# A change to a kernel

A Trainium2 kernel in raw Bass. Each change is traced through the code before it is run; then its result is given, and at the end why.

## The inputs

From the reference program:

~~~python
kernel_name = 'mk_flamingo_gated_d2_seqx_r8_1e4a97'
~~~

The reference program's inputs, by name, type and shape:

~~~text
x: float32 [16, 256, 128]
ctx_1024: float32 [16, 64, 128]
mask_BxS2_if1: int32 [16, 64]
mask_BxS2_ik0: int32 [16, 64]
g_xattn: float32 [2]
g_ffn: float32 [2]
L0_xattn_Wq: float32 [128, 128]
L0_xattn_Wk: float32 [128, 128]
L0_xattn_Wv: float32 [128, 128]
L0_xattn_Wo: float32 [128, 128]
L0_ffn_wqkv: float32 [2, 128, 1536]
L0_ffn_q_scale: float32 [2, 64]
L0_ffn_k_scale: float32 [2, 64]
L0_ffn_wo: float32 [2, 512, 128]
L0_ffn_ln_g: float32 [2, 128]
L0_ffn_ln_b: float32 [2, 128]
L0_ffn_w1: float32 [2, 128, 682]
L0_ffn_b1: float32 [2, 682]
L0_ffn_w2: float32 [2, 341, 128]
L0_ffn_b2: float32 [2, 128]
L1_xattn_Wq: float32 [128, 128]
L1_xattn_bq: float32 [128]
L1_xattn_Wk: float32 [128, 128]
L1_xattn_bk: float32 [128]
L1_xattn_Wv: float32 [128, 128]
L1_xattn_bv: float32 [128]
L1_xattn_Wfc: float32 [128, 128]
L1_xattn_bfc: float32 [128]
L1_ffn_router_w: float32 [8, 128]
L1_ffn_w1: float32 [128, 1536]
L1_ffn_w2: float32 [1536, 128]
~~~

## The kernel

This version passes the check below. Parts that the changes do not touch are left out, as marked.

~~~python
from contextlib import ExitStack
import numpy as np
import concourse.bass as bass
from concourse import mybir
F32 = mybir.dt.float32
F32R = mybir.dt.float32r
BF16 = mybir.dt.bfloat16
I32 = mybir.dt.int32
U32 = mybir.dt.uint32
ALU = mybir.AluOpType
ACT = mybir.ActivationFunctionType
AX_X = mybir.AxisListType.X
P = 128
D = 128
B, S, SC = 16, 256, 64
T = B * S // P
# ... lines 17 to 23 stand in the diff
QK_SCALE = 8
HID = 341
HCH = [128, 128, 85]
# ... lines 27 to 29 left out
UNROLL = 4
AWAY = -2.0e38
PADDED = -1.0e38
def position_tables():
    f = np.float32
    half = np.arange(0, LD, 2, dtype=f)
# ... lines 36 to 43 left out
    cos, sin = np.cos(fr).astype(f), np.sin(fr).astype(f)
    sgn = np.concatenate([-np.ones(LD // 2, f), np.ones(LD // 2, f)])
    c = np.stack([cos * sc * f(QK_SCALE), cos / sc], 1)
    s = np.stack([sin * sc * sgn * f(QK_SCALE), sin / sc * sgn], 1)
    lay = lambda a: a.reshape(UPS, P, 2, LD).transpose(1, 0, 2, 3).reshape(P, -1).astype(f)
    return lay(c), lay(s)
def constants():
    f = np.float32
    p = np.arange(P)
    cos, sin = position_tables()
# ... lines 54 to 60 stand in the diff
    for u in range(UPS):
        for x in range(2):
            w = 2 * u + x
            for slot, kw in enumerate(local_keys(w)):
                off = (kw - w) * WIN if kw is not None else None
                rel = None if off is None else k[None, :] + off - q[:, None]
                bad = np.ones((P, WIN), bool) if rel is None else (rel > 0) | (rel < -WIN)
                m[:, u, x, slot] = np.where(bad, AWAY, 0)
    causal = np.where(k[None, :] > p[:, None], AWAY, 0).astype(f)
    c16 = np.concatenate([np.eye(P, dtype=f), causal, causal, m.reshape(P, -1)], 1)
# ... lines 71 to 73 left out
def after(eng, sem, count):
    if count > 0:
        eng.wait_ge(sem, count)
def settle(eng, totals):
    for sem, count in totals:
        eng.wait_ge(sem, count)
class Shared:
    def __init__(self, nc, a, out, ctx):
        self.nc, self.a, self.out, self.ctx = nc, a, out, ctx
# ... lines 83 to 89 stand in the diff
        self.own = c32[:, P:P + 4]
        self.halves = c32[:, P + 4:P + 6]
        self.iota = c32[:, P + 6:P + 6 + E]
        o, nt = P + 6 + E, UPS * 2 * LD
        self.cos_t, self.sin_t = c32[:, o:o + nt], c32[:, o + nt:o + 2 * nt]
        self.ident16 = c16[:, 0:P]
        self.causal = c16[0:WIN, P:2 * P]
        self.lmask = c16[:, 2 * P:].rearrange("p (u n) -> p u n", u=UPS)
        self.small = sb("small", 64)
        small = self.small
        self.neg_half, self.one = small[:, 0:1], small[:, 1:2]
        self.tg, self.graw = small[:, 2:6], small[:, 6:10]
        self.bq, self.bk = small[:, 10:11], small[:, 11:12]
        self.wq = [sb(f"wq{l}", D) for l in range(2)]
# ... lines 104 to 119 stand in the diff
        return self.ctx.enter_context(self.nc.semaphore(name))
def tok(t, n):
    return t[:, D * n:D * n + D]
def col(v):
    return v.rearrange("(p o) -> p o", o=1)
class Phase:
# ... lines 126 to 129 left out
    def sb(self, label, cols, dt=F32, rows=P):
        return self.mem.enter_context(self.g.nc.sbuf_tensor(f"{self.name}{self.l}_{label}", [rows, cols], dt))
    def many(self, label, n, cols, dt=F32):
        return [self.sb(f"{label}{i}", cols, dt) for i in range(n)]
    def bank(self, label, n=1):
        return self.mem.enter_context(self.g.nc.psum_tensor(f"{self.name}{self.l}_{label}", [P, 512 * n], F32))
# ... lines 136 to 148 left out
def load_mlp_weights(sp, g, l):
    a, bias = g.a, g.a["L0_ffn_b1"][l]
# ... lines 151 to 164 left out
class Norm:
    def __init__(self, g, name):
        self.g = g
        self.s_st, self.s_rs, self.s_nm = (g.sem(f"{name}_{i}") for i in ("stats", "rstd", "norm"))
    def stats(self, v, k, t, src):
        after(v, self.s_nm, k - 1)
        v.bn_stats(t[:, 0:6], src).then_inc(self.s_st, 1)
        v.wait_ge(self.s_st, 2 * k + 1)
        v.bn_aggr(t[:, 6:8], t[:, 0:6]).then_inc(self.s_st, 1)
    def rstd(self, g, k, t):
        g.wait_ge(self.s_st, 2 * k + 2)
        after(g, self.s_nm, k - 1)
        g.tensor_scalar(t[:, 8:9], t[:, 7:8], 1e-5, None, ALU.add).then_inc(self.s_rs, 1)
        g.wait_ge(self.s_rs, 2 * k + 1)
        g.tensor_tensor(t[:, 9:10], t[:, 8:9], self.g.neg_half, ALU.pow).then_inc(self.s_rs, 1)
    def norm(self, v, k, t, dst, src):
        v.wait_ge(self.s_rs, 2 * k + 2)
        v.tensor_scalar(dst, src, t[:, 6:7], t[:, 9:10], ALU.subtract, ALU.mult).then_inc(self.s_nm, 1)
    def totals(self, k):
        return [(self.s_st, 2 * k), (self.s_rs, 2 * k), (self.s_nm, k)]
# ... lines 185 to 204 stand in the diff
    def sync(self, sp):
        g, a = self.g, self.g.a
        for h in range(2):
            sp.dma_start(self.seqs(self.ctx2T)[:, :, h, :], a["ctxT"].rearrange("p (b k) -> p b k", k=SC)).then_inc(self.s_w, 16)
        sp.dma_start(self.maski[0][:, :], a["mask_BxS2_if1"].rearrange("b s -> (b s)").partition_broadcast(P))\
            .then_inc(self.s_mask, 16)
        sp.dma_start(g.bv[:, :], a["L1_xattn_bv"].partition_broadcast(P)).then_inc(self.s_mask, 16)
        sp.wait_ge(self.s_mask, self.n_mask)
# ... lines 213 to 218 stand in the diff
            act.dma_start(self.wv[:, D * l:D * l + D], a[f"L{l}_xattn_WvT"]).then_inc(self.s_w, 16)
        for l in range(2):
            act.dma_start(g.wk[l][:, :], a[f"L{l}_xattn_WkT"]).then_inc(self.s_w, 16)
        act.dma_start(self.maski[1][:, :], a["mask_BxS2_ik0"].rearrange("b s -> (b s)").partition_broadcast(P))\
            .then_inc(self.s_mask, 16)
# ... lines 224 to 239 stand in the diff
        g = self.g
        pe.wait_ge(self.s_w, self.n_w)
        for n in range(B):
            after(pe, self.s_ve, 2 * (n - 3))
            pe.matmul(self.ps_v[n % 4][:, 0:2 * D], self.ctx2T[:, P * n:P * n + P], self.wv[:, :], start=True, stop=True)\
                .then_inc(self.s_vp, 1)
            if n == 3:
                for l in range(2):
                    for i in range(2):
                        m = pe.matmul(self.ps_k[l][:, 512 * i:512 * i + 512].rearrange("p (b k) -> p b k", k=SC), g.wk[l][:, :],
                                      self.seqs(self.ctx2T)[:, B // 2 * i:B // 2 * i + B // 2, 0, :], start=True, stop=True)
                    m.then_inc(self.s_k, 1)
    def vector(self, v):
        g = self.g
        v.wait_ge(self.s_mask, self.n_mask)
        for n in range(B):
            v.wait_ge(self.s_vp, n + 1)
            v.tensor_copy(tok(g.vall[0], n), self.ps_v[n % 4][:, 0:D]).then_inc(self.s_ve, 1)
            v.tensor_tensor(tok(g.vall[1], n), self.ps_v[n % 4][:, D:2 * D], g.bv[:, :], ALU.add).then_inc(self.s_ve, 1)
# ... lines 259 to 304 stand in the diff
        self.ps_x, self.ps_o, self.ps_d, self.ps_w = (self.bank(f"ps{i}") for i in range(4))
# ... lines 306 to 368 stand in the diff
                              start=False, stop=True)
        m.then_inc(self.s_s, 1)
# ... lines 371 to 388 stand in the diff
            m = pe.matmul(self.ps_o[32 * j:32 * j + 32, S * half:S * half + S], self.vblk[b % 2][:, at:at + 32],
                          self.eT[2 * (b % 2) + half][:, S * j:S * j + S], start=True, stop=True)
# ... lines 391 to 400 stand in the diff
            after(pe, self.s_on, 2 * k)
            for t in range(2):
# ... lines 403 to 409 stand in the diff
            pe.wait_ge(self.s_e, 2 * k + 2)
            after(pe, self.s_oc, k)
# ... lines 412 to 445 stand in the diff
            after(pe, self.s_up, k)
# ... lines 447 to 461 stand in the diff
            for t in range(2):
                m = pe.matmul(self.ps_w[:, D * t:D * t + D], self.onT[b % 2][:, P * t:P * t + P], g.wo[l][:, :], start=True, stop=True)
            m.then_inc(self.s_w, 1)
    def scalar_begin(self, act, l):
        pass
    def exponentials(self, act, l, b, half):
        k = B * l + b
        act.wait_ge(self.s_t, 2 * k + half + 1)
        after(act, self.s_o, k - 1)
# ... lines 471 to 516 stand in the diff
            act.wait_ge(self.s_up, b + 1)
            for t in range(2):
                act.activation(tok(g.y, 2 * b + t), tok(g.x, 2 * b + t), ACT.Identity, bias=st[:, 20 + t:21 + t],
                               scale=st[:, 18 + t:19 + t]).then_inc(self.s_yn, 1)
    def statistics(self, v, signal, k, st, src):
        for t in range(2):
            v.bn_stats(st[:, 6 * t:6 * t + 6], src[:, D * t:D * t + D]).then_inc(signal, 1)
        v.wait_ge(signal, 4 * k + 2)
# ... lines 525 to 533 stand in the diff
        if t == 0:
            after(v, self.s_m, k - 1)
        v.tensor_reduce(self.mx[b % 2][:, XH * t:XH * t + XH], self.ps_s[:, :].rearrange("p (h k) -> p h k", k=SC), AX_X, ALU.max,
# ... lines 537 to 543 stand in the diff
            if l:
# ... lines 545 to 554 stand in the diff
            after(v, self.s_nt, k - 1)
            pairs = self.ps_d[:, :].rearrange("p (r c) -> p r c", c=32)
            inv = self.inv[b % 2][:, :].rearrange("p (r e) -> p r e", e=2)
            v.reciprocal(inv, pairs[:, :, 16:18]).then_inc(self.s_on, 1)
            v.wait_ge(self.s_on, 2 * k + 1)
            v.tensor_tensor(self.on[b % 2][:, :].rearrange("p (r e d) -> p r e d", e=2, d=XD),
                            pairs[:, :, 0:16].rearrange("p r (e d) -> p r e d", e=2),
                            inv.unsqueeze(3).broadcast_to([P, XH, 2, XD]), ALU.mult).then_inc(self.s_on, 1)
        b = s
        if 0 <= b < B:
# ... lines 565 to 574 stand in the diff
            self.statistics(v, self.s_yst, b, self.yst[b % 2], g.x[:, S * b:S * b + S])
        b = s
        if 0 <= b < B:
            k, st = B * l + b, self.st[b % 2]
            v.wait_ge(self.s_rs, 2 * k + 2)
            after(v, self.s_x, k - 1)
            for t in range(2):
                v.tensor_scalar(self.h[b % 2][:, P * t:P * t + P], tok(g.x, 2 * b + t), st[:, 12 + 2 * t:13 + 2 * t],
                                st[:, 18 + t:19 + t], ALU.subtract, ALU.mult).then_inc(self.s_nm, 1)
        b = s - 1
# ... lines 585 to 592 stand in the diff
            else:
# ... lines 594 to 613 stand in the diff
        p.tensor_tensor(st[:, 18:20], st[:, 16:18], self.g.neg_half.broadcast_to([P, 2]), ALU.pow).then_inc(signal, 1)
    def gpsimd(self, p, l, s):
        g = self.g
        b = s
        if 0 <= b < B:
# ... lines 619 to 633 stand in the diff
            p.wait_ge(self.s_yst, 4 * b + 4)
            after(p, self.s_yn, 2 * (b - 1))
            self.root(p, self.s_yrs, b, 4, st)
# ... lines 637 to 657 stand in the diff
            p.wait_ge(self.s_kb, min(k + 4, B * l + B))
            if not l:
                after(p, self.s_yrs, 4 * (b - 4))
            for e in range(2):
                src = g.vall[l][SC * e:SC * e + SC, D * b:D * b + D].rearrange("p (r e d) -> p r e d", e=2, d=XD)[:, :, e, :]
                dst = self.vblk[b % 2][SC * e:SC * e + SC, :].rearrange("p (r c) -> p r c", c=32)
                after(p, self.s_vb, 2 * k + e)
                p.tensor_copy(dst[:, :, XD * e:XD * e + XD], src).then_inc(self.s_vb, 1)
def load_shifted(sp, h, s_d, src, n, k):
    r = n % UNROLL
    sp.dma_start(h[r][:, 0:64], src[:, D * n:D * n + 64]).then_inc(s_d[r], 16)
    sp.dma_start(h[r][1:P, 64:D], src[0:P - 1, D * n + 64:D * n + D]).then_inc(s_d[r], 16)
    if n % 2:
        sp.dma_start(h[r][0:1, 64:D], src[P - 1:P, D * n - 64:D * n]).then_inc(s_d[r], 16)
def landed(k):
    return (48 if k % 2 else 32) * (k // UNROLL + 1)
class Local(Phase):
    def __init__(self, g, first=None):
        super().__init__(g, "a")
        self.signals = first.signals if first else [g.sem(f"a_{i}") for i in (
# ... lines 678 to 682 left out
        self.s_d = first.s_d if first else [g.sem(f"a_d{i}") for i in range(UNROLL)]
        self.s_vx = first.s_vx if first else [g.sem(f"a_vx{i}") for i in range(2)]
# ... lines 685 to 689 left out
        self.hT, self.hTr = self.many("hT", UNROLL, D, F32R), self.many("hTr", UNROLL, D, F32R)
# ... lines 691 to 695 left out
        self.kTr = self.many("kTr", 2, LP * S)
        self.vt, self.vx = self.many("vt", UNROLL, INNER), self.many("vx", 2, INNER)
        self.e, self.eT = self.many("e", 2, LP * 2 * P), self.many("eT", 2, LP * 2 * P)
        self.oT = self.many("oT", 2, INNER)
        self.ps_qk, self.ps_s, self.ps_t = self.bank("ps_qk", 2), self.bank("ps_s", 2), self.bank("ps_t", 2)
        self.ps_a, self.ps_b = self.bank("ps_a"), self.bank("ps_b")
        self.close()
    def totals(self, l):
        k = T * (l + 1)
        done = [(self.s_tab, 4 * (l + 1)), (self.s_z, 4 * (l + 1)), (self.s_wh, l + 1), (self.s_wr, l + 1), (self.s_qk, 2 * k),
# ... lines 706 to 717 left out
    def project_h(self, pe, dst, n, lo):
        h, hr = self.hT[n % UNROLL], self.hTr[n % UNROLL]
# ... lines 720 to 722 left out
    def tensor(self, pe, l):
        g, ps_s, ps_t, ps_a, ps_b = self.g, self.ps_s, self.ps_t, self.ps_a, self.ps_b
        pe.wait_ge(self.s_wh, l + 1)
        pe.wait_ge(self.s_wr, l + 1)
        for s in range(T + 8):
            n = s - 5
            if 0 <= n < T:
# ... lines 730 to 733 left out
                for i in range(2):
                    pe.matmul(ps_s[:, 512 * i:512 * i + 512], g.ident16, g.lmask[:, u, :].unsqueeze(1).broadcast_to([P, 2, 2 * P]),
                              start=True, stop=False)
                    for c in range(4):
                        pair, x = 2 * i + c // 2, c % 2
                        at = P * (2 * pair + x)
                        ky = self.kTr[b % 2][:, S * pair:S * pair + S].rearrange("p (w k) -> p w k", k=WIN)
                        own, other = local_keys(2 * u + x)
# ... lines 742 to 768 left out
            if 0 <= n < T:
# ... lines 770 to 776 left out
                for pair in range(LP):
                    for x in range(2):
                        vv = self.vx[b % 2] if 2 * u + x == 2 else self.vt[n % UNROLL]
                        at = P * (2 * pair + x)
# ... lines 781 to 819 left out
    def scalar(self, act, l):
# ... lines 821 to 823 left out
        for s in range(T + 6):
# ... lines 825 to 837 left out
            if 0 <= n < T:
# ... lines 839 to 841 left out
                for i in range(2 * LP):
                    act.activation(self.e[n % 2][:, P * i:P * i + P], self.ps_s[:, P * i:P * i + P], ACT.Exp,
                                   bias=stat[:, i:i + 1], accum_out=stat[:, 8 + i:9 + i]).then_inc(self.s_e, 1)
# ... lines 845 to 878 left out
    def vector(self, v, l):
        g, ps_s, ps_t, ps_qk = self.g, self.ps_s, self.ps_t, self.ps_qk
# ... lines 881 to 891 left out
        for s in range(T + 8):
# ... lines 893 to 924 left out
            if 0 <= n < T:
# ... lines 926 to 928 left out
                for e in range(2):
                    dst = self.qbd[n % 2][LD * e:LD * e + LD, :].rearrange("p (r e q) -> p r e q", e=2, q=WIN)[:, :, e, :]
# ... lines 931 to 937 left out
            if 0 <= n < T:
# ... lines 939 to 942 left out
                for i in range(2):
                    v.wait_ge(self.s_sq, 2 * k + i + 1)
                    at = slice(INNER * i, INNER * i + INNER)
# ... lines 946 to 986 left out
class Mlp(Phase):
    def __init__(self, g, first=None):
# ... lines 989 to 991 left out
        self.s_z, self.s_t, self.s_hc, self.s_g, self.s_a, self.s_y, self.s_yc, self.s_gl, self.s_ac, self.s_up = self.signals
# ... lines 993 to 996 left out
        self.h, self.hn, self.hT = self.many("h", UNROLL, D), self.many("hn", 2, D), self.many("hT", 2, D)
        self.st = self.many("st", 2, 16)
        self.gl, self.act, self.yo = self.many("gl", 2, 3 * P), self.many("act", 2, 3 * P), self.many("yo", 2, D)
        self.ps_x, self.ps_y = [self.bank(f"ps_x{i}") for i in range(2)], [self.bank(f"ps_y{i}") for i in range(2)]
        self.ps_a, self.ps_g = [self.bank(f"ps_a{i}") for i in range(2)], [self.bank(f"ps_g{i}") for i in range(2)]
        self.close()
    def totals(self, l):
        k = T * (l + 1)
        done = [(self.s_z, 4 * (l + 1)), (self.s_gl, 3 * k), (self.s_ac, 3 * k)] + ([(self.s_up, T)] if l else [])
# ... lines 1006 to 1048 left out
    def scalar(self, act, l):
        g = self.g
        act.wait_ge(g.s_mw, g.n_mw * (l + 1))
        for s in range(T + 5):
# ... lines 1053 to 1061 left out
            if 0 <= n < T:
# ... lines 1063 to 1065 left out
                for c, w in enumerate(HCH):
                    act.activation(self.gl[u][0:w, P * c:P * c + P], self.ps_g[u][0:w, P * c:P * c + P], ACT.Gelu,
                                   bias=g.vec[0:w, 5 + c:6 + c]).then_inc(self.s_gl, 1)
    def vector(self, v, l):
# ... lines 1070 to 1072 left out
        for s in range(T + 9):
            n = s - 6
            if 0 <= n < T:
# ... lines 1076 to 1079 left out
                for c, w in enumerate(HCH):
                    at = slice(P * c, P * c + P)
# ... lines 1082 to 1093 left out
            if 0 <= n < T:
# ... lines 1095 to 1097 left out
                dst = self.yo[n % 2][:, :] if l else tok(g.y, n)
# ... lines 1099 to 1119 left out
        self.h, self.hT, self.st = self.many("h", 2, D), self.many("hT", 2, D), self.many("st", 2, 16)
# ... lines 1121 to 1123 left out
        self.ps_y, self.ps_x, self.ps_r = self.bank("ps_y", 2), self.bank("ps_x"), self.bank("ps_r")
# ... lines 1125 to 1394 left out
~~~

## The check

Each version is built for the chip and then run in the instruction-level simulator with its race detector on. The run must end, and the outputs must be finite and agree with the reference within bounds. A version can fail by a data race, a semaphore race, a deadlock, NaN or inf, wrong values, a read of memory that it has not written, or a refusal by the build. The simulator fills memory that was never written with NaN and refuses most reads of bytes that still belong to an earlier tile. The race detector takes semaphore waits and drains, with what follows from them, as order. Queue order serves between TensorE's matmuls and transposes, except in the row-tile case below; on another engine it does not order a compute instruction's write after an earlier compute instruction's read, whatever the distance. It also counts as data races, when nothing orders them, two engines on one PSUM bank and 32-partition quadrant, reads included; two matmuls from different row tiles of one tiling mode into one bank and quadrant; and two Pool instructions in which different Q7 cores both read or both write the same 16 partitions, the cores being counted from each operand's start partition. A wait on an engine's compute instruction covers its earlier compute instructions. Most reads of SBUF or PSUM bytes last written under another tensor's name are refused, padding included.

## Change 1, to the kernel above

~~~diff
--- before.py
+++ after.py
@@ -17,7 +17,7 @@
 UPS = S // P
 XH, XD = 16, 8
 XG = XH // 4
-RING = 4
+RING, STACKS = 4, 5
 LH, LD, WIN = 8, 64, 64
 LP = LH // 2
 INNER = LH * LD
@@ -54,7 +54,8 @@
     own = ((p[:, None] % 32 // XD == np.arange(4)[None, :]) | (p[:, None] == 96)).astype(f)
     half = (p[:, None] // SC == np.arange(2)[None, :]).astype(f)
     iota = np.broadcast_to(np.arange(E, dtype=f), (P, E))
-    c32 = np.concatenate([np.eye(P, dtype=f), own, half, iota, cos, sin], 1)
+    heads = np.concatenate([np.repeat(np.eye(XH, dtype=f), SC, 1), np.ones((XH, XH * SC), f)]).reshape(P, -1)
+    c32 = np.concatenate([np.eye(P, dtype=f), own, half, iota, cos, sin, heads], 1)
     q = p % WIN
     m = np.zeros((P, UPS, 2, 2, WIN), f)
     k = np.arange(WIN)
@@ -83,7 +84,8 @@
         def sb(name, cols, dt=F32, rows=P):
             return ctx.enter_context(nc.sbuf_tensor(name, [rows, cols], dt))
         self.x, self.y, self.y2 = sb("x", T * D), sb("y", T * D), sb("y2", T * D)
-        self.c32 = sb("c32", a["c32"].shape[1])
+        self.n32 = a["c32"].shape[1] - 2 * P
+        self.c32 = sb("c32", self.n32)
         self.c16 = sb("c16", a["c16"].shape[1], BF16)
         c32, c16 = self.c32, self.c16
         self.ident = c32[:, 0:P]
@@ -104,16 +106,17 @@
         self.wk = [sb(f"wk{l}", D) for l in range(2)]
         self.wo = [sb(f"wo{l}", D) for l in range(2)]
         self.bv = sb("bv", D)
-        self.kT = [sb(f"kT{l}", B * SC) for l in range(2)]
         self.vall = [sb(f"vall{l}", B * D) for l in range(2)]
-        self.padrow = [sb(f"padrow{l}", B * SC, F32, 1) for l in range(2)]
         self.bfcr, self.bfc = sb("bfcr", D), sb("bfc", D)
         self.wqkv, self.lwo = sb("wqkv", 3 * INNER), sb("lwo", LP * D)
         self.scl = sb("scl", 4 * LD)
         self.mw1, self.mw2 = sb("mw1", 2 * HID), sb("mw2", 3 * D)
         self.vec = sb("vec", 8)
         self.w1, self.w2, self.rw = sb("w1", CH * P), sb("w2", CH * D), sb("rw", E)
-        self.xq = [nc.dram_tensor(f"x_q{i}", (P, 2 * S), F32).ap() for i in range(RING)]
+        self.xq = [nc.dram_tensor(f"x_q{i}", (P, 2 * S), F32).ap() for i in range(STACKS)]
+        self.xk = [nc.dram_tensor(f"x_k{l}", (2 * P + 1, B * SC), F32).ap() for l in range(2)]
+        self.xc = nc.dram_tensor("x_c", (2 * XH, B * SC), F32).ap()
+        self.s_xk, self.n_xk = ctx.enter_context(nc.semaphore("xk")), 16 * 7
         self.s_aw, self.s_mw, self.s_ew = (ctx.enter_context(nc.semaphore(i)) for i in ("aw", "mw", "ew"))
         self.n_aw, self.n_mw = 16 * 8, 16 * 13
     def sem(self, name):
@@ -185,20 +188,23 @@
 class Setup(Phase):
     def __init__(self, g):
         super().__init__(g, "c")
-        self.s_w, self.s_mask, self.s_load, self.s_clear, self.s_tanh, self.s_c16, self.s_k, self.s_ks, self.s_md, \
-            self.s_vp, self.s_ve = (g.sem(f"c_{i}") for i in ("w", "mask", "load", "clear", "tanh", "c16", "k", "ks", "md",
-                                                               "vp", "ve"))
+        self.s_w, self.s_mask, self.s_load, self.s_clear, self.s_tanh, self.s_c16, self.s_k, self.s_kh, self.s_md, \
+            self.s_vp, self.s_ve, self.s_kr, self.s_hd, self.s_hr = (g.sem(f"c_{i}") for i in ("w", "mask", "load", "clear", "tanh", "c16", "k", "kh", "md",
+                                                               "vp", "ve", "kr", "hd", "hr"))
         self.room()
         self.c16f = self.sb("c16f", g.a["c16"].shape[1])
         self.ctx2T = self.sb("ctx2T", B * P)
         self.wv = self.sb("wv", 2 * D)
         self.maski, self.maskf = self.many("maski", 2, B * SC, I32), self.many("maskf", 2, B * SC)
+        self.kTh, self.kTr, self.kT = self.many("kTh", 2, B * SC, F32R), self.many("kTr", 2, B * SC), self.sb("kT", B * SC)
+        self.padrow = [self.sb(f"padrow{l}", B * SC, F32, 1) for l in range(2)]
+        self.headf, self.head = self.sb("headf", XH * SC, F32, 2 * XH), self.sb("head", XH * SC, F32R, 2 * XH)
         self.ps_k, self.ps_v = [self.bank(f"ps_k{l}", 2) for l in range(2)], [self.bank(f"ps_v{i}") for i in range(4)]
         self.close()
         self.n_w, self.n_mask, self.n_load = 16 * 6, 16 * 4, 16 * 11
     def totals(self):
         return [(self.s_w, self.n_w), (self.s_mask, self.n_mask), (self.s_load, self.n_load), (self.s_clear, 2),
-                (self.s_tanh, 1), (self.s_c16, 1), (self.s_k, 2), (self.s_ks, 2), (self.s_md, 7), (self.s_vp, B),
+                (self.s_tanh, 1), (self.s_c16, 1), (self.s_k, 2), (self.s_kh, 2), (self.s_kr, 2), (self.s_hd, 16), (self.s_hr, 1), (self.g.s_xk, self.g.n_xk), (self.s_md, 8), (self.s_vp, B),
                 (self.s_ve, 2 * B)]
     def seqs(self, t):
         return t[:, :].rearrange("p (b h k) -> p b h k", h=2, k=SC)
@@ -213,6 +219,16 @@
         sp.dma_start(g.x[:, :].rearrange("p (t d) -> p t d", d=D), a["x"].rearrange("b (u p) d -> p (b u) d", p=P))\
             .then_inc(self.s_load, 16)
         sp.dma_start(g.bq, col(a["L1_xattn_bq"])).then_inc(self.s_load, 16)
+        sp.dma_start(self.headf[:, :], a["c32"][:, g.n32:].rearrange("(h a) c -> h a c", h=2 * XH)).then_inc(self.s_hd, 16)
+        for l in range(2):
+            sp.wait_ge(self.s_kh, l + 1)
+            sp.dma_start(g.xk[l][0:P, :], self.kTh[l][:, :].bitcast(F32)).then_inc(g.s_xk, 16)
+            sp.wait_ge(self.s_md, 2 * l + 2)
+            sp.dma_start(g.xk[l][2 * P:2 * P + 1, :], self.padrow[l][:, :]).then_inc(g.s_xk, 16)
+            sp.wait_ge(self.s_kr, l + 1)
+            sp.dma_start(g.xk[l][P:2 * P, :], self.kTr[l][:, :]).then_inc(g.s_xk, 16)
+        sp.wait_ge(self.s_hr, 1)
+        sp.dma_start(g.xc, self.head[:, :].bitcast(F32)).then_inc(g.s_xk, 16)
     def scalar(self, act):
         g, a = self.g, self.g.a
         for l in range(2):
@@ -224,16 +240,17 @@
         act.dma_start(g.bk, col(a["L1_xattn_bk"])).then_inc(self.s_mask, 16)
         act.wait_ge(self.s_mask, self.n_mask)
         act.dma_start(self.c16f[:, :], a["c16"]).then_inc(self.s_load, 16)
-        act.dma_start(g.c32[:, :], a["c32"]).then_inc(self.s_load, 16)
+        act.dma_start(g.c32[:, :], a["c32"][:, 0:g.n32]).then_inc(self.s_load, 16)
         act.dma_start(g.graw[:, 0:2], a["g_xattn"].partition_broadcast(P)).then_inc(self.s_load, 16)
         act.dma_start(g.graw[:, 2:4], a["g_ffn"].partition_broadcast(P)).then_inc(self.s_load, 16)
         act.dma_start(g.bfcr[:, :], a["L1_xattn_bfc"].partition_broadcast(P)).then_inc(self.s_load, 16)
         for l in range(2):
             act.dma_start(g.wq[l][:, :], a[f"L{l}_xattn_WqT"]).then_inc(self.s_load, 16)
             act.dma_start(g.wo[l][:, :], a[f"L{l}_xattn_{('WoT', 'WfcT')[l]}"]).then_inc(self.s_load, 16)
-        for l in range(2):
-            act.wait_ge(self.s_k, l + 1)
-            act.activation(g.kT[l][:, :], self.ps_k[l][:, :], ACT.Identity, bias=g.bk if l else 0.0).then_inc(self.s_ks, 1)
+        act.wait_ge(self.s_k, 1)
+        act.activation(self.kTh[0][:, :], self.ps_k[0][:, :], ACT.Copy).then_inc(self.s_kh, 1)
+        act.wait_ge(self.s_md, 7)
+        act.activation(self.kTh[1][:, :], self.kT[:, :], ACT.Copy).then_inc(self.s_kh, 1)
         act.wait_ge(self.s_load, self.n_load)
         act.activation(g.tg, g.graw, ACT.Tanh).then_inc(self.s_tanh, 1)
     def tensor(self, pe):
@@ -259,46 +276,58 @@
         for l in range(2):
             v.tensor_copy(self.maskf[l][:, :], self.maski[l][:, :]).then_inc(self.s_md, 1)
             v.wait_ge(self.s_md, 1 + 2 * l)
-            v.tensor_scalar(g.padrow[l][:, :], self.maskf[l][0:1, :], 0.0, -1e10 * XD ** 0.5 if l else PADDED,
+            v.tensor_scalar(self.padrow[l][:, :], self.maskf[l][0:1, :], 0.0, -1e10 * XD ** 0.5 if l else PADDED,
                             ALU.is_equal, ALU.mult).then_inc(self.s_md, 1)
+        v.wait_ge(self.s_kh, 1)
+        v.tensor_tensor(self.kTr[0][:, :], self.ps_k[0][:, :], self.kTh[0][:, :], ALU.subtract).then_inc(self.s_kr, 1)
         v.wait_ge(self.s_md, 4)
         v.tensor_scalar(self.maskf[1][:, :], self.maskf[1][:, :], 0.0, None, ALU.not_equal).then_inc(self.s_md, 1)
         v.wait_ge(self.s_md, 5)
-        v.wait_ge(self.s_ks, 2)
-        v.tensor_tensor(g.kT[1][:, :], g.kT[1][:, :], self.maskf[1][:, :], ALU.mult).then_inc(self.s_md, 1)
+        v.wait_ge(self.s_k, 2)
+        v.tensor_scalar(self.kT[:, :], self.ps_k[1][:, :], g.bk, None, ALU.add).then_inc(self.s_md, 1)
+        v.wait_ge(self.s_md, 6)
+        v.tensor_tensor(self.kT[:, :], self.kT[:, :], self.maskf[1][:, :], ALU.mult).then_inc(self.s_md, 1)
+        v.wait_ge(self.s_kh, 2)
+        v.tensor_tensor(self.kTr[1][:, :], self.kT[:, :], self.kTh[1][:, :], ALU.subtract).then_inc(self.s_kr, 1)
         v.wait_ge(self.s_tanh, 1)
         v.tensor_scalar(g.bfc[:, :], g.bfcr[:, :], g.tg[:, 1:2], None, ALU.mult).then_inc(self.s_md, 1)
     def gpsimd(self, p):
         g = self.g
         for t, value in ((g.neg_half, -0.5), (g.one, 1.0)):
             p.memset(t, value).then_inc(self.s_clear, 1)
+        p.wait_ge(self.s_hd, 16)
+        p.tensor_copy(self.head[:, :], self.headf[:, :]).then_inc(self.s_hr, 1)
+        p.wait_ge(self.s_hr, 1)
+        p.wait_ge(self.s_hd, 16)
+        p.tensor_copy(self.head[:, :], self.headf[:, :]).then_inc(self.s_hr, 1)
+        p.wait_ge(self.s_hr, 1)
         p.wait_ge(self.s_load, self.n_load)
         p.tensor_copy(g.c16[:, :], self.c16f[:, :]).then_inc(self.s_c16, 1)
 class Cross(Phase):
-    STEPS = B + 11
+    STEPS = B + 12
     def __init__(self, g, first=None):
         super().__init__(g, "x")
         self.signals = first.signals if first else [g.sem(f"x_{i}") for i in (
-            "z", "kh", "kr", "oh", "src", "st", "rs", "nm", "x", "xc", "q", "qh", "ql", "kb", "vb", "s", "mx", "m", "mc", "t",
+            "z", "src", "st", "rs", "nm", "x", "xc", "q", "qh", "ql", "kb", "vb", "s", "mx", "m", "mc", "t",
             "e", "o", "on", "w", "up", "yst", "yrs", "yn", "oc", "ot", "nt", "nc", "bf")]
-        self.s_z, self.s_kh, self.s_kr, self.s_oh, self.s_src, self.s_st, self.s_rs, self.s_nm, self.s_x, self.s_xc, self.s_q, \
+        self.s_z, self.s_src, self.s_st, self.s_rs, self.s_nm, self.s_x, self.s_xc, self.s_q, \
             self.s_qh, self.s_ql, self.s_kb, self.s_vb, self.s_s, self.s_mx, self.s_m, self.s_mc, self.s_t, self.s_e, self.s_o, \
             self.s_on, self.s_w, self.s_up, self.s_yst, self.s_yrs, self.s_yn, self.s_oc, \
             self.s_ot, self.s_nt, self.s_nc, self.s_bf = self.signals
-        self.s_qd = first.s_qd if first else [g.sem(f"x_qd{i}") for i in range(RING)]
-        self.s_qs = first.s_qs if first else [g.sem(f"x_qs{i}") for i in range(RING)]
-        self.s_md = first.s_md if first else [g.sem(f"x_md{i}") for i in range(RING)]
+        self.s_qd = first.s_qd if first else [g.sem(f"x_qd{i}") for i in range(STACKS)]
+        self.s_qs = first.s_qs if first else [g.sem(f"x_qs{i}") for i in range(STACKS)]
+        self.s_md = first.s_md if first else [g.sem(f"x_md{i}") for i in range(STACKS)]
     def begin(self, l):
         self.room(l)
         self.ksrc = self.sb("ksrc", XG * B * SC)
-        self.stack, self.kblk = self.many("stack", RING, XG * S, F32R), self.many("kblk", RING, XG * S, F32R)
+        self.stacks, self.kblks = self.sb("stack", STACKS * XG * S, F32R), self.sb("kblk", RING * XG * S, F32R)
+        self.stack, self.kblk = ([t[:, XG * S * i:XG * S * i + XG * S] for i in range(n)] for t, n in ((self.stacks, STACKS), (self.kblks, RING)))
         self.st, self.yst = self.many("st", 2, 20), self.many("yst", 2, 24)
         self.h, self.hT = self.many("h", 2, S), self.many("hT", 2, S)
         self.q = self.many("q", 2, 2 * S, F32R)
         self.mx, self.mT = self.many("mx", 2, 2 * XH), self.many("mT", 2, S, F32R)
         self.vblk = self.many("vblk", 2, XH // 2 * 32)
         self.eT = self.many("eT", 4, 4 * S)
-        self.kTh, self.kTr, self.oneh = self.eT[0][:, :].bitcast(F32R), self.eT[1], self.eT[2][0:XH, :].bitcast(F32R)
         self.od, self.inv = self.many("od", 2, 2 * S), self.many("inv", 2, 2 * XH)
         self.on, self.onT = self.many("on", 2, S), self.many("onT", 2, S)
         self.ps_s, self.ps_t = self.bank("ps_s", 2), self.bank("ps_t", 2)
@@ -306,63 +335,62 @@
         self.close()
     def totals(self, l):
         k = B * (l + 1)
-        done = [(self.s_z, (RING + 4) * (l + 1)), (self.s_kh, l + 1), (self.s_kr, l + 1), (self.s_oh, l + 1),
-                (self.s_src, self.n_src * (l + 1)), (self.s_st, 4 * k), (self.s_rs, 2 * k), (self.s_nm, 2 * k), (self.s_vb, 2 * k),
+        done = [(self.s_z, 4 * (l + 1)), (self.s_src, 16 * (5 + RING) * (l + 1)), (self.s_st, 4 * k), (self.s_rs, 2 * k), (self.s_nm, 2 * k), (self.s_vb, 2 * k),
                 (self.s_s, 2 * k), (self.s_mx, 2 * k), (self.s_t, 2 * k), (self.s_e, 2 * k), (self.s_on, 2 * k),
                 (self.s_yst, 4 * B), (self.s_yrs, 4 * B), (self.s_yn, 2 * B)] + ([(self.s_bf, B)] if l else [])
         done += [(s, k) for s in (self.s_x, self.s_xc, self.s_q, self.s_qh, self.s_ql, self.s_kb, self.s_m, self.s_mc,
                                   self.s_o, self.s_w, self.s_up, self.s_oc, self.s_ot, self.s_nt, self.s_nc)]
-        done += [(s, 48 * ((k - 1 - i) // RING + 1)) for i, s in enumerate(self.s_qd)]
-        done += [(s, 16 * ((k - 1 - i) // RING + 1)) for i, s in enumerate(self.s_qs)]
-        return done + [(s, 16 * ((k - 1 - i) // RING + 1)) for i, s in enumerate(self.s_md)]
-    n_src = 16 * (4 * 4 + RING)
+        done += [(s, 48 * ((k - 1 - i) // STACKS + 1)) for i, s in enumerate(self.s_qd)]
+        done += [(s, 16 * ((k - 1 - i) // STACKS + 1)) for i, s in enumerate(self.s_qs)]
+        return done + [(s, 16 * ((k - 1 - i) // STACKS + 1)) for i, s in enumerate(self.s_md)]
     def sync_begin(self, sp, l):
-        sp.wait_ge(self.s_kh, l + 1)
-        sp.wait_ge(self.s_kr, l + 1)
-        for j in range(XG):
-            at, rows = slice(B * SC * j, B * SC * j + B * SC), slice(32 * j, 32 * j + 32)
-            sp.dma_start(self.ksrc[0:32, at], self.eT[0][rows, :]).then_inc(self.s_src, 16)
-            sp.dma_start(self.ksrc[32:64, at], self.kTr[rows, :]).then_inc(self.s_src, 16)
-            sp.dma_start(self.ksrc[64:96, at], self.eT[0][rows, :]).then_inc(self.s_src, 16)
-            sp.dma_start(self.ksrc[96:97, at], self.g.padrow[l][:, :]).then_inc(self.s_src, 16)
-        sp.wait_ge(self.s_oh, l + 1)
+        g = self.g
+        sp.wait_ge(g.s_xk, g.n_xk)
+        for i in range(3):
+            src = g.xk[l][P * (i % 2):P * (i % 2) + P, :].rearrange("(j r) c -> r j c", j=XG)
+            sp.dma_start(self.ksrc[32 * i:32 * i + 32, :].rearrange("r (j c) -> r j c", j=XG), src).then_inc(self.s_src, 16)
+        pad = g.xk[l][2 * P:2 * P + 1, :].unsqueeze(1).broadcast_to([1, XG, B * SC])
+        sp.dma_start(self.ksrc[96:97, :].rearrange("r (j c) -> r j c", j=XG), pad).then_inc(self.s_src, 16)
+        ones = g.xc[XH:XH + 1, :].unsqueeze(1).broadcast_to([1, STACKS, XG * S])
+        sp.dma_start(self.stacks[96:97, :].rearrange("r (i c) -> r i c", i=STACKS).bitcast(F32), ones).then_inc(self.s_src, 16)
         for t in self.kblk:
-            sp.dma_start(t[97:97 + XH, :].bitcast(F32), self.eT[2][0:XH, :]).then_inc(self.s_src, 16)
+            sp.dma_start(t[97:97 + XH, :].bitcast(F32), g.xc[0:XH, :]).then_inc(self.s_src, 16)
     def sync(self, sp, l, s):
-        b = s - 4
-        if 0 <= b < B:
-            k = B * l + b
-            sp.wait_ge(self.s_mc, k + 1)
-            dst = self.stack[k % RING][97:97 + XH, :].rearrange("r (j c) -> r j c", j=XG)
-            src = self.mT[b % 2][0:XH, :].unsqueeze(1).broadcast_to([XH, XG, S])
-            sp.dma_start(dst.bitcast(F32), src.bitcast(F32)).then_inc(self.s_md[k % RING], 16)
         b = s - 2
         if 0 <= b < B:
             k = B * l + b
-            r, rows = k % RING, self.g.xq[k % RING]
-            after(sp, self.s_t, 2 * (k - RING + 1))
-            sp.wait_ge(self.s_qs[r], 16 * (k // RING + 1))
+            r, rows = k % STACKS, self.g.xq[k % STACKS]
+            after(sp, self.s_t, 2 * (k - STACKS + 1))
+            sp.wait_ge(self.s_qs[r], 16 * (k // STACKS + 1))
             for i in range(3):
                 src = rows[:, S * (i // 2):S * (i // 2) + S].rearrange("(j r) c -> r j c", j=XG)
                 dst = self.stack[r][32 * i:32 * i + 32, :].rearrange("r (j c) -> r j c", j=XG)
                 sp.dma_start(dst.bitcast(F32), src).then_inc(self.s_qd[r], 16)
+        b = s - 5
+        if 0 <= b < B:
+            k = B * l + b
+            sp.wait_ge(self.s_mc, k + 1)
+            dst = self.stack[k % STACKS][97:97 + XH, :].rearrange("r (j c) -> r j c", j=XG)
+            src = self.mT[b % 2][0:XH, :].unsqueeze(1).broadcast_to([XH, XG, S])
+            sp.dma_start(dst.bitcast(F32), src.bitcast(F32)).then_inc(self.s_md[k % STACKS], 16)
         b = s - 1
         if 0 <= b < B:
             k = B * l + b
-            r = k % RING
-            after(sp, self.s_qd[r], 48 * (k // RING))
+            r = k % STACKS
+            after(sp, self.s_qd[r], 48 * (k // STACKS))
             sp.wait_ge(self.s_qh, k + 1)
             sp.wait_ge(self.s_ql, k + 1)
             sp.dma_start(self.g.xq[r], self.q[b % 2][:, :].bitcast(F32)).then_inc(self.s_qs[r], 16)
     def scores(self, pe, l, b, t):
         k = B * l + b
         if t == 0:
-            pe.wait_ge(self.s_qd[k % RING], 48 * (k // RING + 1))
+            pe.wait_ge(self.s_src, 16 * (5 + RING) * (l + 1))
+            pe.wait_ge(self.s_qd[k % STACKS], 48 * (k // STACKS + 1))
             pe.wait_ge(self.s_kb, k + 1)
         after(pe, self.s_mx, 2 * k + t)
         for j in range(XG):
             at = slice(S * j, S * j + S)
-            m = pe.matmul(self.ps_s[:, at], self.stack[k % RING][0:97, S * j + P * t:S * j + P * t + P], self.kblk[k % RING][0:97, at],
+            m = pe.matmul(self.ps_s[:, at], self.stack[k % STACKS][0:97, S * j + P * t:S * j + P * t + P], self.kblk[k % RING][0:97, at],
                           start=True, stop=bool(l or t))
             if not l and t == 0:
                 m = pe.matmul(self.ps_s[:, at], self.g.ident16[0:SC, :], self.g.causal[:, 0:SC].unsqueeze(1).broadcast_to([SC, 4, SC]),
@@ -371,18 +399,17 @@
     def shifted_scores(self, pe, l, b, half):
         k = B * l + b
         if half == 0:
-            pe.wait_ge(self.s_md[k % RING], 16 * (k // RING + 1))
+            pe.wait_ge(self.s_md[k % STACKS], 16 * (k // STACKS + 1))
         after(pe, self.s_e, 2 * k + half)
         for i in range(4):
             j, dst = 2 * half + i // 2, self.ps_t[:, S * i:S * i + S]
             at = S * j + P * (i % 2)
-            m = pe.matmul(dst, self.kblk[k % RING][0:113, at:at + P], self.stack[k % RING][0:113, S * j:S * j + S], start=True, stop=bool(l))
+            m = pe.matmul(dst, self.kblk[k % RING][0:113, at:at + P], self.stack[k % STACKS][0:113, S * j:S * j + S], start=True, stop=bool(l))
             if not l:
                 m = pe.matmul(dst[:, 0:SC], self.g.causal, self.g.ident16[0:SC, 0:SC], start=False, stop=True)
         m.then_inc(self.s_t, 1)
     def tensor_begin(self, pe, l):
-        pe.wait_ge(self.s_src, self.n_src * (l + 1))
-        pe.wait_ge(self.s_z, (RING + 4) * (l + 1))
+        pass
     def values(self, pe, b, half):
         for j in range(4):
             at = 32 * (4 * half + j)
@@ -391,10 +418,20 @@
         return m
     def tensor(self, pe, l, s):
         g = self.g
-        b = s - 3
+        b = s - 4
         if 0 <= b < B:
             self.scores(pe, l, b, 0)
-        b = s - 7
+        b = s - 5
+        if 0 <= b < B:
+            k = B * l + b
+            pe.wait_ge(self.s_mx, 2 * k + 2)
+            pe.wait_ge(self.s_qh, min(k + 4, B * l + B))
+            pe.wait_ge(self.s_ql, min(k + 4, B * l + B))
+            after(pe, self.s_mc, k)
+            for t in range(2):
+                m = pe.transpose(self.ps_x[0:XH, S + P * t:S + P * t + P], self.mx[b % 2][:, XH * t:XH * t + XH], g.ident)
+            m.then_inc(self.s_m, 1)
+        b = s - 8
         if 0 <= b < B:
             k = B * l + b
             pe.wait_ge(self.s_oc, k + 1)
@@ -403,7 +440,7 @@
                 for i in range(2):
                     m = pe.transpose(self.ps_d[:, S * t + P * i:S * t + P * i + P], self.od[b % 2][:, S * i + P * t:S * i + P * t + P], g.ident)
             m.then_inc(self.s_ot, 1)
-        b = s - 6
+        b = s - 7
         if 0 <= b < B:
             k = B * l + b
             pe.wait_ge(self.s_vb, 2 * k + 2)
@@ -412,34 +449,24 @@
             self.values(pe, b, 0)
         b = s - 4
         if 0 <= b < B:
-            k = B * l + b
-            pe.wait_ge(self.s_mx, 2 * k + 2)
-            pe.wait_ge(self.s_qh, min(k + 3, B * l + B))
-            pe.wait_ge(self.s_ql, min(k + 3, B * l + B))
-            after(pe, self.s_mc, k)
-            for t in range(2):
-                m = pe.transpose(self.ps_x[0:XH, S + P * t:S + P * t + P], self.mx[b % 2][:, XH * t:XH * t + XH], g.ident)
-            m.then_inc(self.s_m, 1)
-        b = s - 3
-        if 0 <= b < B:
             self.scores(pe, l, b, 1)
-        b = s - 5
-        if 0 <= b < B:
-            self.shifted_scores(pe, l, b, 0)
-        b = s - 6
-        if 0 <= b < B:
-            self.values(pe, b, 1).then_inc(self.s_o, 1)
         b = s - 1
         if 0 <= b < B:
             k = B * l + b
             pe.wait_ge(self.s_nm, 2 * k + 2)
             after(pe, self.s_qh, k)
             after(pe, self.s_ql, k)
-            after(pe, self.s_mc, k - 2)
+            after(pe, self.s_mc, k - 3)
             for t in range(2):
                 m = pe.transpose(self.ps_x[:, P * t:P * t + P], self.h[b % 2][:, P * t:P * t + P], g.ident)
             m.then_inc(self.s_x, 1)
-        b = s - 8
+        b = s - 6
+        if 0 <= b < B:
+            self.shifted_scores(pe, l, b, 0)
+        b = s - 7
+        if 0 <= b < B:
+            self.values(pe, b, 1).then_inc(self.s_o, 1)
+        b = s - 9
         if 0 <= b < B:
             k = B * l + b
             pe.wait_ge(self.s_on, 2 * k + 2)
@@ -447,15 +474,15 @@
             for t in range(2):
                 m = pe.transpose(self.ps_w[:, S + P * t:S + P * t + P], self.on[b % 2][:, P * t:P * t + P], g.ident)
             m.then_inc(self.s_nt, 1)
-        b = s - 5
-        if 0 <= b < B:
-            self.shifted_scores(pe, l, b, 1)
         b = s - 1
         if 0 <= b < B:
             k = B * l + b
             pe.wait_ge(self.s_xc, k + 1)
             pe.matmul(self.ps_x[:, 0:S], g.wq[l][:, :], self.hT[b % 2][:, :], start=True, stop=True).then_inc(self.s_q, 1)
-        b = s - 8
+        b = s - 6
+        if 0 <= b < B:
+            self.shifted_scores(pe, l, b, 1)
+        b = s - 9
         if 0 <= b < B:
             k = B * l + b
             pe.wait_ge(self.s_nc, k + 1)
@@ -471,46 +498,46 @@
         act.activation(self.eT[2 * (b % 2) + half][:, :], self.ps_t[:, :], ACT.Exp, scale=XD ** -0.5).then_inc(self.s_e, 1)
     def scalar(self, act, l, s):
         g = self.g
-        b = s - 4
+        b = s - 5
         if 0 <= b < B:
             k = B * l + b
             act.wait_ge(self.s_m, k + 1)
-            i = (k - 2) % RING
-            after(act, self.s_md[i], 16 * ((k - 2) // RING + 1) if k > 1 else 0)
+            i = (k - 2) % STACKS
+            after(act, self.s_md[i], 16 * ((k - 2) // STACKS + 1) if k > 1 else 0)
             act.activation(self.mT[b % 2][0:XH, :], self.ps_x[0:XH, S:2 * S], ACT.Copy).then_inc(self.s_mc, 1)
-        b = s - 5
+        b = s - 1
+        if 0 <= b < B:
+            k = B * l + b
+            act.wait_ge(self.s_x, k + 1)
+            after(act, self.s_q, k - 1)
+            act.activation(self.hT[b % 2][:, :], self.ps_x[:, 0:S], ACT.Copy).then_inc(self.s_xc, 1)
+        b = s - 6
         if 0 <= b < B:
             self.exponentials(act, l, b, 0)
-        b = s - 6
+        b = s - 7
         if 0 <= b < B:
             k = B * l + b
             act.wait_ge(self.s_o, k + 1)
             after(act, self.s_ot, k - 1)
             act.activation(self.od[b % 2][:, :], self.ps_o[:, :], ACT.Copy).then_inc(self.s_oc, 1)
-        b = s - 1
-        if 0 <= b < B:
-            k = B * l + b
-            act.wait_ge(self.s_x, k + 1)
-            after(act, self.s_q, k - 1)
-            act.activation(self.hT[b % 2][:, :], self.ps_x[:, 0:S], ACT.Copy).then_inc(self.s_xc, 1)
-        b = s - 8
+        b = s - 9
         if 0 <= b < B:
             k = B * l + b
             act.wait_ge(self.s_nt, k + 1)
             after(act, self.s_w, k - 1)
             act.activation(self.onT[b % 2][:, :], self.ps_w[:, S:2 * S], ACT.Copy).then_inc(self.s_nc, 1)
-        b = s - 5
-        if 0 <= b < B:
-            self.exponentials(act, l, b, 1)
         b = s - 1
         if 0 <= b < B:
             k = B * l + b
             act.wait_ge(self.s_q, k + 1)
             after(act, self.s_ql, k - 1)
-            i = (k - 2) % RING
-            after(act, self.s_qs[i], 16 * ((k - 2) // RING + 1) if k > 1 else 0)
+            i = (k - 2) % STACKS
+            after(act, self.s_qs[i], 16 * ((k - 2) // STACKS + 1) if k > 1 else 0)
             act.activation(self.q[b % 2][:, 0:S], self.ps_x[:, 0:S], ACT.Identity, bias=g.bq if l else 0.0).then_inc(self.s_qh, 1)
-        b = s - 10
+        b = s - 6
+        if 0 <= b < B:
+            self.exponentials(act, l, b, 1)
+        b = s - 11
         if not l and 0 <= b < B:
             st = self.yst[b % 2]
             act.wait_ge(self.s_yrs, 4 * b + 4)
@@ -525,9 +552,7 @@
         for t in range(2):
             v.bn_aggr(st[:, 12 + 2 * t:14 + 2 * t], st[:, 6 * t:6 * t + 6]).then_inc(signal, 1)
     def vector_begin(self, v, l):
-        v.tensor_copy(self.kTh, self.g.kT[l][:, :]).then_inc(self.s_kh, 1)
-        v.wait_ge(self.s_kh, l + 1)
-        v.tensor_tensor(self.kTr[:, :], self.g.kT[l][:, :], self.kTh, ALU.subtract).then_inc(self.s_kr, 1)
+        pass
     def maxima(self, v, l, b, t):
         k = B * l + b
         v.wait_ge(self.s_s, 2 * k + t + 1)
@@ -537,7 +562,7 @@
                         negate=True).then_inc(self.s_mx, 1)
     def vector(self, v, l, s):
         g = self.g
-        b = s - 9
+        b = s - 10
         if 0 <= b < B:
             k = B * l + b
             v.wait_ge(self.s_w, k + 1)
@@ -545,10 +570,10 @@
                 v.wait_ge(self.s_bf, b + 1)
             v.scalar_tensor_tensor(out=g.x[:, S * b:S * b + S], in0=self.ps_w[:, 0:S], scalar=g.tg[:, l:l + 1],
                                    in1=g.x[:, S * b:S * b + S], op0=ALU.mult, op1=ALU.add).then_inc(self.s_up, 1)
-        b = s - 3
+        b = s - 4
         if 0 <= b < B:
             self.maxima(v, l, b, 0)
-        b = s - 7
+        b = s - 8
         if 0 <= b < B:
             k = B * l + b
             v.wait_ge(self.s_ot, k + 1)
@@ -565,10 +590,10 @@
             k = B * l + b
             after(v, self.s_nm, 2 * (k - 1))
             self.statistics(v, self.s_st, k, self.st[b % 2], g.x[:, S * b:S * b + S])
-        b = s - 3
+        b = s - 4
         if 0 <= b < B:
             self.maxima(v, l, b, 1)
-        b = s - 9
+        b = s - 10
         if not l and 0 <= b < B:
             v.wait_ge(self.s_up, b + 1)
             after(v, self.s_yn, 2 * (b - 1))
@@ -585,8 +610,8 @@
         if 0 <= b < B:
             k = B * l + b
             v.wait_ge(self.s_qh, k + 1)
-            i = (k - 2) % RING
-            after(v, self.s_qs[i], 16 * ((k - 2) // RING + 1) if k > 1 else 0)
+            i = (k - 2) % STACKS
+            after(v, self.s_qs[i], 16 * ((k - 2) // STACKS + 1) if k > 1 else 0)
             if l:
                 v.scalar_tensor_tensor(out=self.q[b % 2][:, S:2 * S], in0=self.ps_x[:, 0:S], scalar=g.bq,
                                        in1=self.q[b % 2][:, 0:S], op0=ALU.add, op1=ALU.subtract).then_inc(self.s_ql, 1)
@@ -594,20 +619,13 @@
                 v.tensor_tensor(self.q[b % 2][:, S:2 * S], self.ps_x[:, 0:S], self.q[b % 2][:, 0:S], ALU.subtract)\
                     .then_inc(self.s_ql, 1)
     def gpsimd_begin(self, p, l):
-        for t in self.stack:
-            p.memset(t[96:97, :].bitcast(F32), 1.0).then_inc(self.s_z, 1)
-        p.wait_ge(self.s_z, (RING + 4) * l + RING)
         for t in self.vblk:
             p.memset(t[:, :], 0.0).then_inc(self.s_z, 1)
-        p.tensor_copy(self.oneh.rearrange("p (h k) -> p h k", k=SC),
-                      self.g.ident[0:XH, 0:XH].unsqueeze(2).broadcast_to([XH, XH, SC])).then_inc(self.s_oh, 1)
-        p.wait_ge(self.s_z, (RING + 4) * l + RING + 2)
-        p.wait_ge(self.s_oh, l + 1)
+        p.wait_ge(self.s_z, 4 * l + 2)
         for t in self.vblk:
             p.tensor_copy(t[:, :].rearrange("p (r c) -> p r c", c=32)[:, :, 16:18],
                           self.g.halves.unsqueeze(1).broadcast_to([P, XH // 2, 2])).then_inc(self.s_z, 1)
-        p.wait_ge(self.s_z, (RING + 4) * (l + 1))
-        p.wait_ge(self.s_src, self.n_src * (l + 1))
+        p.wait_ge(self.s_z, 4 * (l + 1))
     def root(self, p, signal, k, each, st):
         p.tensor_scalar(st[:, 16:18], st[:, 13:16:2], 1e-5, None, ALU.add).then_inc(signal, 1)
         p.wait_ge(signal, each * k + 1)
@@ -619,15 +637,15 @@
             k = B * l + b
             p.wait_ge(self.s_st, 4 * k + 4)
             after(p, self.s_nm, 2 * (k - 1))
-            after(p, self.s_vb, 2 * (k - 5))
+            after(p, self.s_vb, 2 * (k - 6))
             self.root(p, self.s_rs, k, 2, self.st[b % 2])
         b = s - 2
         if l and 0 <= b < B:
-            p.wait_ge(self.s_vb, 2 * (B + max(b - 3, 0)))
+            p.wait_ge(self.s_vb, 2 * (B + max(b - 4, 0)))
             p.wait_ge(self.s_nm, 2 * (B + b) + 2)
             x = g.x[:, S * b:S * b + S].rearrange("p (t d) -> p t d", d=D)
             p.tensor_tensor(x, x, g.bfc[:, :].unsqueeze(1).broadcast_to([P, 2, D]), ALU.add).then_inc(self.s_bf, 1)
-        b = s - 10
+        b = s - 11
         if not l and 0 <= b < B:
             st = self.yst[b % 2]
             p.wait_ge(self.s_vb, 2 * min(b + 5, B))
@@ -637,21 +655,22 @@
             p.tensor_scalar(st[:, 22:24], st[:, 12:15:2], -1.0, None, ALU.mult).then_inc(self.s_yrs, 1)
             p.wait_ge(self.s_yrs, 4 * b + 3)
             p.tensor_tensor(st[:, 20:22], st[:, 22:24], st[:, 18:20], ALU.mult).then_inc(self.s_yrs, 1)
-        b = s - 2
+        b = s - 3
         if 0 <= b < B:
             k = B * l + b
             after(p, self.s_t, 2 * (k - RING + 1))
+            p.wait_ge(self.s_src, 16 * (5 + RING) * (l + 1))
             after(p, self.s_vb, 2 * (B * l + max(b - 3, 0)))
-            p.wait_ge(self.s_rs, 2 * min(k + 3, B * l + B))
+            p.wait_ge(self.s_rs, 2 * min(k + 4, B * l + B))
             if l:
-                p.wait_ge(self.s_bf, b + 1)
+                p.wait_ge(self.s_bf, min(b + 2, B))
             else:
                 after(p, self.s_yrs, 4 * (b - 7))
             kb = self.kblk[k % RING][0:97, :].rearrange("p (j h k) -> p j h k", h=4, k=SC)
             src = self.ksrc[0:97, :].rearrange("p (j b k) -> p j b k", j=XG, k=SC)[:, :, b, :]
             p.tensor_tensor(kb, src.unsqueeze(2).broadcast_to([97, XG, 4, SC]),
                             g.own[0:97, :].unsqueeze(1).unsqueeze(3).broadcast_to([97, XG, 4, SC]), ALU.mult).then_inc(self.s_kb, 1)
-        b = s - 5
+        b = s - 6
         if 0 <= b < B:
             k = B * l + b
             after(p, self.s_o, k - 1)
~~~

### Trace

1. The diff hunk by hunk.
 - Constants: `STACKS = 5`. `heads` adds 256 columns to `c32`: one-hots [16,1024] over ones [16,1024], as [128,256].
 - Shared: SBUF `c32` has `n32` columns. `kT` and `padrow` leave. DRAM `xq` x5, `xk`, `xc` and semaphore `xk` (`n_xk = 16 * 7`) arrive.
 - Setup init: new semaphores kh, kr, hd, hr; new tensors `kTh`, `kTr`, `kT`, `padrow`, `headf`, `head`; new totals.
 - Setup sync: load of `headf`, six stores to `xk`, one store to `xc`.
 - Setup scalar and vector: K is split into high part and residual here.
 - Setup gpsimd: `headf` is converted into `head`.
 - Cross init and begin: `stacks` and `kblks` become single tensors, and the aliases in `eT` go.
 - Cross sync_begin: loads come from `xk` and `xc`.
 - Cross steps: most lags grow by one, stack rings go to 5, and several blocks are reordered.
 - Begin functions: `s_z` drops to 4 per layer; the one-hot copy and memsets go.

2. Constant shapes. `heads` has 32 x 1024 = 32768 elements, which is 128 x 256, matching `- 2 * P`. The view `"(h a) c -> h a c"` with h=32 gives [32,4,256], the 1024 columns of `headf` per row. Rows 0..15 are one-hots and row 16 is ones, as `g.xc[0:XH]` and `g.xc[XH:XH+1]` read them. The destination is written in two dimensions and the source in three with equal counts; what the builder says to that is not printed.

3. `s_md` counts in Setup. The loop gives 1, 2, 3, 4; not_equal gives 5; the bias add gives 6; the multiply gives 7; `bfc` gives 8. ACT's `wait_ge(self.s_md, 7)` meets the finished `kT`. The total `(self.s_md, 8)` agrees. Padrow 0 is increment 2 and padrow 1 is increment 4, which `2 * l + 2` names.

4. Does VectorE meet ACT in `ps_k`? For layer 0, ACT reads `ps_k[0]` and increments `s_kh`; VectorE waits `s_kh` 1 before its subtraction. For layer 1, only VectorE reads `ps_k[1]`, after `s_k` 2. The layer 0 subtraction has one PSUM input and one SBUF input, which the Trainium skill's PSUM page allows. `g.bk` was covered by `s_mask`. `kTr[1]` follows `s_kh` 2, itself behind `s_md` 7. No conflict remains.

5. `s_xk`: three stores per layer and one for `xc` make seven, 112 in all, equal to `n_xk`. Nobody waits for an intermediate value; `sp.wait_ge(g.s_xk, g.n_xk)` asks for the whole count.

6. The `head` conversion on Pool. The printed lines contain the block twice:
 `p.wait_ge(self.s_hd, 16)`, `p.tensor_copy(self.head[:, :], self.headf[:, :]).then_inc(self.s_hr, 1)`, `p.wait_ge(self.s_hr, 1)`, then the same three lines again.
 Thus `s_hr` goes 0 to 1 at the first copy and 1 to 2 at the second, while the totals hold `(self.s_hr, 1)`.
 Is copy 2 ordered after copy 1? Yes: the wait for `s_hr` 1 stands between, and at that point only copy 1 can have supplied it.
 Is the final `p.wait_ge(self.s_hr, 1)` of use? It is already met by copy 1, so it does not cover copy 2.

7. Who reads `head`? SP: `sp.wait_ge(self.s_hr, 1)` then `sp.dma_start(g.xc, self.head[:, :].bitcast(F32))`. Value 1 is reached by copy 1. From there two things may go on together: SP's DMA reads partitions 0..31 of `head`, and Pool's copy 2 writes the same 32 x 1024 elements. Is there another path from copy 2 to SP? Before that wait SP passes `s_mask`, `s_kh` 2, `s_md` 4 and `s_kr` 2. `s_kh` comes from ACT, behind `s_k` and `s_md` 7; `s_md` and `s_kr` come from VectorE, behind `s_mask`, `s_k` and `s_kh`; `s_k` comes from PE, behind `s_w` and `s_ve`. None of the printed waits is on a Pool increment. In the other direction, copy 2 waits for `s_hd` and `s_hr` only, never for `s_xk`, so the read does not precede it either. In time copy 2 probably ends well before SP arrives, but nothing states it. The two accesses are unordered: a write against a DMA read of `head`.

8. Is it a semaphore race too? The first wait for 1 can be met only by copy 1, since copy 2 is issued behind Pool's own wait. A later increment passing a lower wait is ordinary counting. The values are equal in both copies, so the result itself would not change.

9. Cross, source counts. sync_begin issues 3 + 1 + 1 + 4 = 9 DMAs, `16 * (5 + RING)` = 144 per layer. PE and Pool wait for that total before the first `scores` and before the first `kblk` write, so rows 96 and 97..112 are written before being read.

10. Stack ring. Batch k=5 writes slot 0 after `s_t` 2*(5-4)=2, which is both halves of batch 0. PE reaches those halves at step 6 and SP needs them at its step 7. `kblk` at k=4 waits for `s_t` 2, again batch 0, at Pool step 7. The last, b=15, loads at step 17 and waits for `s_t` 22, batch 10, PE step 16. No cycle.

11. `ps_x` halves. At step s=10, PE transposes `mx` of batch 5 after `s_qh` and `s_ql` 9, so batch 8's reads of columns 0:256 are over. The `h` transpose of batch 9 waits for `s_mc` 6, batch 5's copy, which ACT does first in that step. The bank is never shared at once.

12. Pool waits at s=10: `kb` of batch 7 waits for `s_rs` 2*11, batch 10, produced earlier in the same step. With l set, `s_bf` min(9,16) is batch 8, also earlier in that step. STEPS = 28 covers the longest lag, 11, for b=15 at s=26. The transpose lag 5 and the SP `s_md` lag 5 meet in one step without a cycle.

13. Weighing. Rings, counts and lags of Cross close. What remains is the doubled copy: its second write of `head` stands unordered against the `xc` store, on every schedule, and it is met in Setup before anything else. The forecast is a data race on `head` between Pool's second `tensor_copy` and SP's DMA read.

Verdict before the run: it fails with a data race (chance of passing: 6 in 100).

### Result

The version failed with a data race.

~~~text
RaceCondition: Single-core race (core 0)
READ(c0_head) without proper synchronization with prior op WRITE(c0_head) which is Pool instruction #8, but this READ is only synchronized with Pool instructions through #7. The current op is SDMA packets on HWDGE queue of SP (qSPDynamicHW) engines 0,1,2,3,4,5,6,7,8,9,10,11,12,13,14,15 (#13 on engine 0).
Prior Instruction I-20372 :  PL TensorCopy wait:S[c_hd]>=16 out=[dt.float32r@c0_head_set:[[1024, 32], [1, 1024]]] in=[dt.float32@c0_headf_set:[[1024, 32], [1, 1024]]]  update:S[c_hr]++1
Current Instruction I-73 :  SP DMACopy wait:S[c_hr]>=1 out=[dt.float32@x_c_set:[[1024, 32], [1, 1024]]] in=[dt.float32@c0_head_set:[[1024, 32], [1, 1024]]] queue=qSPDynamicHW mode=Copy oob_is_err=True cce_op=AluOpType.bypass single_packet=False ant_dge_precooked=True  update:S[xk]+=16
~~~

## Trying a fix

Steps 6 and 7 found this: the prior write, I-20372 (Pool instruction #8), is the repeated `head` copy; SP's I-73, waiting `c_hr` >= 1, covers Pool only through #7. A repair must leave one copy before the `xc` store, matching total 1; deleting the repeat does that.

~~~diff
--- before.py
+++ after.py
@@ -299,7 +299,4 @@
         p.tensor_copy(self.head[:, :], self.headf[:, :]).then_inc(self.s_hr, 1)
         p.wait_ge(self.s_hr, 1)
-        p.wait_ge(self.s_hd, 16)
-        p.tensor_copy(self.head[:, :], self.headf[:, :]).then_inc(self.s_hr, 1)
-        p.wait_ge(self.s_hr, 1)
         p.wait_ge(self.s_load, self.n_load)
         p.tensor_copy(g.c16[:, :], self.c16f[:, :]).then_inc(self.s_c16, 1)
~~~

With one copy left, `s_hr` ends at 1, so SP's wait covers the only write of `head`, and the total `(self.s_hr, 1)` is exact. The patch adds no wait or memory. The remaining risk is a fault in Cross that the early stop hid; its ring reuse, the Pool waits between `kb`, `vb` and `root`, and the `ps_x` hand-overs recount correctly at the new lags, so a pass is likely. Chance of passing: 90 in 100.

The patched version passed the check.

The run confirms that one `head` copy passes the check; it was not run on a chip. The patch cures the fault and gives up nothing, since the deleted copy wrote the same values. "A repair must leave one copy" is too strong: keeping both, with SP's wait and the total for `s_hr` raised to 2, would also order both writes before the store. The Cross hunks passed together; none was tested alone.

## Why change 1 failed

The deciding rule comes from the check's text: between an engine's write and a DMA's read, only semaphore waits, drains and what follows from them count as order, and a wait for a count covers the increments up to it, not a later write by the same engine. Before the change each layer made one one-hot copy, and SP's wait for `s_oh` at `l + 1` covered it.

On a chip the engines run unsynchronized, as the Trainium skill's overview says, so an overlap is possible; but the second copy stores the same values over already finished ones, so wrong data is unlikely. Harm there is unclear and not run.

The trace in hindsight. The forecast was right, by the right cause. Steps 6 and 7 decided it. Step 7's "`s_k` comes from PE, behind `s_w` and `s_ve`" is false for `s_ve`: `pe.wait_ge(self.s_w, self.n_w)` stands before it, but up to n = 3, where the K matmuls are issued, `after(pe, self.s_ve, 2 * (n - 3))` has a count of 0 or less and makes no wait. The slip leaves the conclusion alone, since `s_ve` is incremented by VectorE and not by Pool. Step 1's "the one-hot copy and memsets go" holds for the memsets of `stack` only; those of `vblk` stay. The patched version settles for the simulator the matters of steps 2, 9, 10, 11 and 12: the unequal view ranks, the source counts, the rings and the lags. Step 10's and 12's claims of no cycle were sampled.

To carry over. When a block that writes and signals stands twice in a diff, count its increments against the reader's wait and the totals: a wait for the first increment does not cover the second write.
